# A change to a kernel

A Trainium2 kernel in raw Bass for eight cores. Each change is traced through the code before it is run; then its result is given, and at the end why.

## The inputs

The reference program's inputs, by name, type and shape, before any split over the cores:

~~~text
dense_ctx: float32 [2048, 16]
ids: int32 [2048, 32]
tbl_0: float32 [12500, 256]
tbl_1: float32 [1000, 256]
tbl_2: float32 [1250, 256]
tbl_3: float32 [12500, 256]
tbl_4: float32 [1250, 256]
tbl_5: float32 [1250, 256]
tbl_6: float32 [1000, 256]
tbl_7: float32 [12500, 256]
tbl_8: float32 [12500, 256]
tbl_9: float32 [1250, 256]
tbl_10: float32 [1250, 256]
tbl_11: float32 [1250, 256]
tbl_12: float32 [1250, 256]
tbl_13: float32 [1250, 256]
tbl_14: float32 [1250, 256]
tbl_15: float32 [1250, 256]
tbl_16: float32 [1250, 256]
tbl_17: float32 [12500, 256]
tbl_18: float32 [1000, 256]
tbl_19: float32 [1250, 256]
tbl_20: float32 [12500, 256]
tbl_21: float32 [12500, 256]
tbl_22: float32 [1250, 256]
tbl_23: float32 [1000, 256]
tbl_24: float32 [1000, 256]
tbl_25: float32 [1000, 256]
tbl_26: float32 [1250, 256]
tbl_27: float32 [1250, 256]
tbl_28: float32 [1000, 256]
tbl_29: float32 [1250, 256]
tbl_30: float32 [1250, 256]
tbl_31: float32 [1000, 256]
W_top1: float32 [512, 512]
b_top1: float32 [512]
W_top2: float32 [512, 256]
b_top2: float32 [256]
W_top3: float32 [256, 1]
~~~

## The kernel

This version passes the check below.

~~~python
from contextlib import ExitStack
import concourse.bass as bass
from concourse import mybir
P = 128
F32 = mybir.dt.float32
F32R = mybir.dt.float32r
I32 = mybir.dt.int32
U32 = mybir.dt.uint32
ALU = mybir.AluOpType
ACT = mybir.ActivationFunctionType
CORES = 8
N_FEAT = 32
DEPTH = 256
HALVES = DEPTH // P
N_DENSE = 16
TILES = 2
ROWS = TILES * P
LOOKED = (1, 6, 18, 23, 24, 25)
N_LOOK = len(LOOKED)
GATHERED = tuple(f for f in range(N_FEAT) if f not in LOOKED)
F = len(GATHERED)
SLOTS = GATHERED + LOOKED
ROW_TILES = 8
CHUNKS = 2 * N_LOOK
CHUNK_TILES = ROW_TILES // 2
GATHERS = ROWS * F // P
UNITS = GATHERS // 2
UNIT = 2 * P
LAST_UNIT = UNITS - 1
SPLIT_FROM = 1
SPLIT_CHUNK = 2 * SPLIT_FROM
PART_RING = 3
assert UNITS * UNIT == ROWS * F
X_RING = 28
PACE = 320
ONEHOT_RING = 4
STAGE_RING = 8
QUAD = P // N_FEAT
Q = P // QUAD
QUADS = TILES * Q
GROUP = 4
TILE_GROUPS = Q // GROUP
K_TILES = 4
B = 8
BLOCKS = ((8, 0), (16, 0), (24, 0), (24, 16))
SQUARES = (8, 24)
EARLY_BLOCKS, LATE_BLOCKS = (1, 2), (0, 3)
T_COLUMNS = (slice(16, 24), slice(24, 32), slice(0, 16))
T_PIECES = len(T_COLUMNS)
WARM_FIRST, WARM_IDS, WARM_LAST = 20, 14, 8
FIRST_CHUNKS = 3
LOOK_AT = {0: tuple(range(FIRST_CHUNKS)), **{step: (FIRST_CHUNKS + step - 1,) for step in range(1, CHUNKS - FIRST_CHUNKS + 1)}}
DOTS_FROM = CHUNKS - FIRST_CHUNKS
ONEHOTS_AHEAD = 2
QUADS_A_STEP = 5
def copied_at(step):
    if step < DOTS_FROM:
        return (step - 1,) if step > 0 else ()
    return (step - 1, step) if step == DOTS_FROM else (step,)
def quads_until(step):
    if step < DOTS_FROM:
        return 0
    whole = UNIT * min(step, UNITS) // F // QUAD
    return whole if step >= UNITS else min(whole, QUADS_A_STEP * (step - DOTS_FROM + 1))
HALF_QUADS = (UNIT * LAST_UNIT + P) // F // QUAD
assert QUADS - GROUP < HALF_QUADS < QUADS
GROUP_STARTS = (*range(0, QUADS, GROUP), HALF_QUADS, QUADS)
GROUPS = len(GROUP_STARTS) - 1
GROUPS_UNTIL_TILE = (TILE_GROUPS, GROUPS)
PAIR = 2 * N_FEAT
PAIRED_FROM = 15
def group_of(q):
    g = max(g for g in range(GROUPS) if GROUP_STARTS[g] <= q)
    return g, q - GROUP_STARTS[g], GROUP_STARTS[g + 1] - GROUP_STARTS[g]
def groups_until(step):
    return sum(end <= quads_until(step) for end in GROUP_STARTS[1:])
FIRST_DONE = next(step for step in range(UNITS) if quads_until(step) >= Q)
STAGES = (None, None, "turn", "layer1a", "layer1b", "layer2", "layer3")
FIRST_TILE_AT = {FIRST_DONE + k: what for k, what in enumerate(STAGES)}
LAYER1_PARTS = {"layer1a": (0, 1), "layer1b": (2, 3)}
def by_dve(u):
    if u <= DOTS_FROM:
        return u % 2 == 0
    if FIRST_DONE < u <= FIRST_DONE + 2:
        return False
    return u % 2 == 0 and u != LAST_UNIT
def copied_by_dve(u):
    return sum(by_dve(v) or v == LAST_UNIT for v in range(u))
def copied_by_act(u):
    return sum(not by_dve(v) for v in range(u))
def unit_spans(u, at=0, end=UNIT):
    spans = []
    while at < end:
        row, slot = divmod(UNIT * u + at, F)
        left = end - at
        if slot or left < F:
            piece = (at, row, 1, slot, min(F - slot, left))
        else:
            piece = (at, row, left // F, 0, F)
        spans.append(piece)
        at += piece[2] * piece[4]
    return spans
def row_places():
    return [(q // Q, Q * j + q % Q) for q in range(QUADS) for j in range(QUAD)]
def operand_rows():
    def row(a, b):
        i, m = sorted((SLOTS[a], SLOTS[b]))
        return i * (2 * N_FEAT - i - 1) // 2 + (m - i - 1)
    n_pairs = N_FEAT * (N_FEAT - 1) // 2
    rows = []
    for m0, i0 in BLOCKS:
        for m in range(m0, m0 + B):
            for i in range(i0, i0 + 2 * B):
                if m == i:
                    rows.append(n_pairs + B * SQUARES.index(m0) + m - m0)
                elif m0 <= i < m:
                    rows.append(row(i - B, m - B))
                else:
                    rows.append(row(i, m))
    assert sorted(rows) == list(range(n_pairs + N_DENSE))
    return rows
def build(nc, ids, ids_looked, joined, tables, dense, w1, b1, w2, b2, w3, y):
    H1, H2 = w1.shape[2], w2.shape[2]
    M1, M2 = H1 // P, H2 // P
    TABLE_P = tables[0].shape[0]
    TABLE_SPLIT = TABLE_P // 16 * 16
    with ExitStack() as ctx:
        def sb(name, shape, dt=F32):
            return ctx.enter_context(nc.sbuf_tensor(name, shape, dt))
        def ps(name, shape):
            return ctx.enter_context(nc.psum_tensor(name, shape, F32))
        def sem(name):
            return ctx.enter_context(nc.semaphore(name))
        ids_sb = sb("ids_sb", [P, 2, GATHERS], I32)
        rows_sb = sb("rows_sb", [P, GATHERS], U32)
        X = sb("X", [P, X_RING, DEPTH])
        pace = sb("pace", [P, PACE])
        XT = sb("XT", [P, HALVES, ROWS, N_FEAT])
        ids_row = XT[0:1, 0, 0:N_LOOK * ROWS // N_FEAT, :].bitcast(I32).rearrange("p b f -> p (b f)").rearrange("p (n r) -> p n r", n=N_LOOK)
        ids_f32 = sb("ids_f32", [1, N_LOOK, ROWS], F32R)
        ones = sb("ones", [1, P], F32R)
        ones_f32 = sb("ones_f32", [1, P])
        row_of = sb("row_of", [P, ROW_TILES])
        stage = [sb(f"stage{k}", [P, CHUNK_TILES, DEPTH]) for k in range(STAGE_RING)]
        def chunk_of(q):
            return stage[q % STAGE_RING][0:TABLE_P, :, :]
        onehot = [sb(f"onehot{k}", [P, CHUNK_TILES, ROWS], F32R) for k in range(ONEHOT_RING)]
        part_hi = [sb(f"part_hi{k}", [P, CHUNK_TILES, DEPTH], F32R) for k in range(PART_RING)]
        part_lo = [sb(f"part_lo{k}", [P, CHUNK_TILES, DEPTH], F32R) for k in range(PART_RING)]
        Z = sb("Z", [P, N_FEAT, Q])
        T = sb("T", [P, 2, N_FEAT, N_FEAT // 2])
        TT = sb("TT", [P, K_TILES, P])
        h1 = sb("h1", [P, M1, P])
        h2 = sb("h2", [P, M2, P])
        y_sb = sb("y_sb", [1, TILES, P])
        dense_sb = sb("dense_sb", [P, TILES, N_DENSE])
        w1_sb = sb("w1_sb", [P, K_TILES, H1])
        w2_sb = sb("w2_sb", [P, M1, H2])
        w3_sb = sb("w3_sb", [P, M2])
        b1_sb = sb("b1_sb", [P, M1])
        b2_sb = sb("b2_sb", [P, M2])
        ident = sb("ident", [P, P])
        below = sb("below", [P, B, B])
        xt_ps = [ps(f"xt_ps{k}", [P, HALVES, UNIT]) for k in range(2)]
        dots_ps = [ps(f"dots_ps{k}", [P, GROUP, P]) for k in range(2)]
        def turned_rows(u, h):
            return xt_ps[u % 2][:, h, :]
        def last_rows(e, h):
            if e == 0:
                return xt_ps[LAST_UNIT % 2][:, h, 0:P]
            return (xt_ps[1 - LAST_UNIT % 2][:, 0, 0:P], banks[0][:, 0, :])[h]
        banks = [ps(f"bank{k}", [P, 4, P]) for k in range(4)]
        look_ps = [[banks[h][:, 2 * k:2 * k + 2, :].rearrange("p a b -> p (a b)") for h in range(HALVES)] for k in range(2)]
        PAIR_TILES = CHUNK_TILES // 2
        x_ps = [banks[2 + b][:, :, :].rearrange("p (r a) d -> p r (a d)", r=PAIR_TILES) for b in range(2)]
        turn_banks = [banks[0:3], [xt_ps[0][:, :, :].rearrange("p h (k b) -> p (h k) b", b=P),
                                   dots_ps[0],
                                   xt_ps[1][:, :, :].rearrange("p h (k b) -> p (h k) b", b=P)]]
        TURNED_AT = {EARLY_BLOCKS[0]: (0, 0), EARLY_BLOCKS[1]: (1, 0), LATE_BLOCKS[0]: (2, 0), LATE_BLOCKS[1]: (2, 1)}
        H2_BANK = (0, 1)
        Y_BANK = 2
        WARM_BANK, WARM_BANK_EARLY = 3, 1
        ids_ps = [dots_ps[n // 2 % 2][:, 2 * (n % 2):2 * (n % 2) + 2, :].rearrange("p a b -> p (a b)") for n in range(N_LOOK)]
        ID_PAIRS = (N_LOOK + 1) // 2
        ids_landed = sem("ids_landed")
        ids_row_landed = sem("ids_row_landed")
        ids_f32_ready = sem("ids_f32_ready")
        ones_ready = sem("ones_ready")
        ids_spread = sem("ids_spread")
        chunk_landed = [sem(f"chunk_landed{q}") for q in range(CHUNKS)]
        dense_landed = sem("dense_landed")
        w1_landed = sem("w1_landed")
        w2_landed = sem("w2_landed")
        small_landed = sem("small_landed")
        gathered = [sem(f"gathered{g}") for g in range(GATHERS)]
        paced = sem("paced")
        rows_ready = sem("rows_ready")
        row_of_ready = sem("row_of_ready")
        onehot_ready = sem("onehot_ready")
        looked_up = sem("looked_up")
        hi_ready = sem("hi_ready")
        x_staged = sem("x_staged")
        lo_ready = sem("lo_ready")
        looked_stored = sem("looked_stored")
        ident_zeroed = sem("ident_zeroed")
        ident_ready = sem("ident_ready")
        below_ready = sem("below_ready")
        turned = sem("turned")
        xt_by_dve = sem("xt_by_dve")
        xt_by_act = sem("xt_by_act")
        dots_done = sem("dots_done")
        z_by_dve = sem("z_by_dve")
        z_by_act = sem("z_by_act")
        z_turned = sem("z_turned")
        squares_set = sem("squares_set")
        t_ready = sem("t_ready")
        c_turned = sem("c_turned")
        tt_by_dve = sem("tt_by_dve")
        tt_by_act = sem("tt_by_act")
        h1_summed = sem("h1_summed")
        h1_by_act = sem("h1_by_act")
        h1_by_dve = sem("h1_by_dve")
        h2_summed = sem("h2_summed")
        h2_by_act = sem("h2_by_act")
        h2_by_dve = sem("h2_by_dve")
        y_summed = sem("y_summed")
        y_ready = sem("y_ready")
        y_stored = sem("y_stored")
        block = ctx.enter_context(nc.Block())
        @block.sync
        def _(sp):
            def load_chunk(q):
                n, c = divmod(q, 2)
                if q >= STAGE_RING:
                    freed = q - STAGE_RING
                    if freed < SPLIT_CHUNK:
                        sp.wait_ge(looked_up, HALVES * (freed + 1))
                    else:
                        sp.wait_ge(x_staged, 2 * (freed - SPLIT_CHUNK + 1))
                for rows in (slice(0, TABLE_SPLIT), slice(TABLE_SPLIT, TABLE_P)):
                    sp.dma_start(stage[q % STAGE_RING][rows, :, :],
                                 tables[n][rows, CHUNK_TILES * c:CHUNK_TILES * (c + 1), :]).then_inc(chunk_landed[q], 16)
            sp.dma_start(ids_sb[:, :, :], ids).then_inc(ids_landed, 16)
            sp.dma_start(ids_row[:, :, :], ids_looked).then_inc(ids_row_landed, 16)
            for q in range(CHUNKS):
                load_chunk(q)
            sp.dma_start(dense_sb[:, :, :], dense).then_inc(dense_landed, 16)
            sp.dma_start(w1_sb[:, :, :], w1).then_inc(w1_landed, 16)
            sp.dma_start(w2_sb[:, :, :], w2).then_inc(w2_landed, 16)
            sp.dma_start(b1_sb[:, :], b1).then_inc(small_landed, 16)
            sp.dma_start(b2_sb[:, :], b2).then_inc(small_landed, 16)
            sp.dma_start(w3_sb[:, :], w3).then_inc(small_landed, 16)
            sp.wait_ge(y_ready, TILES)
            sp.dma_start(y, y_sb[:, :, :].rearrange("o t b -> o (t b)")).then_inc(y_stored, 16)
            sp.wait_ge(y_stored, 16)
        @block.gpsimd
        def _(pool):
            pool.iota(row_of[:, :], pattern=[[1, ROW_TILES]], base=0, channel_multiplier=ROW_TILES,
                      allow_small_or_imprecise_dtypes=True).then_inc(row_of_ready, 1)
            pool.memset(ones_f32[:, :], 1.0).then_inc(ones_ready, 1)
            pool.memset(ident[:, :], 0.0).then_inc(ident_zeroed, 1)
            pool.wait_ge(ident_zeroed, 1)
            pool.affine_select(out=ident[:, :], in_=ident[:, :], compare_op=ALU.not_equal, fill=1.0,
                               base=0, pattern=[[-1, P]], channel_multiplier=1).then_inc(ident_ready, 1)
            pool.memset(below[:, :, :], 1.0).then_inc(below_ready, 1)
            pool.wait_ge(below_ready, 1)
            pool.affine_select(out=below[:, :, :], in_=below[:, :, :], compare_op=ALU.is_gt, fill=0.0, base=0,
                               pattern=[[1, B], [-1, B]], channel_multiplier=0).then_inc(below_ready, 1)
            pool.wait_ge(rows_ready, 1)
            for g in range(GATHERS):
                if g > 0:
                    if g >= X_RING and g % 2 == 0:
                        pool.wait_ge(turned, (g - X_RING) // 2 + 1)
                    pool.memset(pace[:, :], 0.0).then_inc(paced, 1)
                    pool.wait_ge(paced, g)
                pool.indirect_dma_start(
                    X[:, g % X_RING, :], None, joined, bass.IndirectOffsetOnAxis(rows_sb[:, g:g + 1], 0)
                ).then_inc(gathered[g], 16)
        @block.tensor
        def _(pe):
            def wait_copied(u):
                if copied_by_dve(u):
                    pe.wait_ge(xt_by_dve, copied_by_dve(u))
                if copied_by_act(u):
                    pe.wait_ge(xt_by_act, copied_by_act(u))
            def turn_unit(u):
                if u >= 2:
                    wait_copied(u - 1)
                for e in range(2):
                    g = 2 * u + e
                    pe.wait_ge(gathered[g], 16)
                    for h in range(HALVES):
                        last = pe.transpose(turned_rows(u, h)[:, e * P:(e + 1) * P], X[:, g % X_RING, h * P:(h + 1) * P],
                                            ident[:, :])
                last.then_inc(turned, 1)
            def turn_half(e):
                if e == 0:
                    wait_copied(LAST_UNIT - 1)
                else:
                    wait_copied(LAST_UNIT)
                    pe.wait_ge(y_ready, 1)
                g = 2 * LAST_UNIT + e
                pe.wait_ge(gathered[g], 16)
                for h in range(HALVES):
                    last = pe.transpose(last_rows(e, h), X[:, g % X_RING, h * P:(h + 1) * P], ident[:, :])
                last.then_inc(turned, 1)
            def keep_warm(turns, bank):
                for _ in range(turns):
                    pe.transpose(banks[bank][:, 0, :], ident[:, :], ident[:, :])
            def spread_ids(pair):
                if pair >= 2:
                    pe.wait_ge(onehot_ready, 4 * (pair - 1))
                tables_left = min(2, N_LOOK - 2 * pair)
                pe.matmul(dots_ps[pair % 2][:, 0:2 * tables_left, :].rearrange("p a b -> p (a b)"), ones[:, :],
                          ids_f32[:, 2 * pair:2 * pair + tables_left, :].rearrange("p n b -> p (n b)"),
                          start=True, stop=True).then_inc(ids_spread, 1)
            def look_up(q):
                n, c = divmod(q, 2)
                pe.wait_ge(chunk_landed[q], 32)
                pe.wait_ge(onehot_ready, q + 1)
                if n < SPLIT_FROM:
                    for h in range(HALVES):
                        if c == 0 and n > 0:
                            pe.wait_ge(looked_stored, HALVES * (n - 1) + h + 1)
                        for r in range(CHUNK_TILES):
                            last = pe.matmul(look_ps[n % 2][h], chunk_of(q)[:, r, h * P:(h + 1) * P],
                                             onehot[q % ONEHOT_RING][0:TABLE_P, r, :].bitcast(F32),
                                             start=(c == 0 and r == 0), stop=(c == 1 and r == CHUNK_TILES - 1))
                        last.then_inc(looked_up, 1)
                    return
                at = q - SPLIT_CHUNK
                for part, ready, count in ((part_hi, hi_ready, at + 1), (part_lo, lo_ready, 2 * at + 2)):
                    pe.wait_ge(ready, count)
                    for h in range(HALVES):
                        if c == 0 and part is part_hi:
                            pe.wait_ge(looked_stored, HALVES * (n - 1) + h + 1)
                        for r in range(CHUNK_TILES):
                            last = pe.matmul(look_ps[n % 2][h], part[q % PART_RING][0:TABLE_P, r, h * P:(h + 1) * P],
                                             onehot[q % ONEHOT_RING][0:TABLE_P, r, :],
                                             start=(c == 0 and part is part_hi and r == 0),
                                             stop=(c == 1 and part is part_lo and r == CHUNK_TILES - 1))
                        if part is part_lo:
                            last.then_inc(looked_up, 1)
            def dots(first, end):
                for q in range(first, end):
                    g, place, size = group_of(q)
                    if q == 0:
                        pe.wait_ge(looked_stored, HALVES * N_LOOK)
                    if g >= 2 and place == 0:
                        pe.wait_ge(z_by_dve, g - 1)
                        pe.wait_ge(z_by_act, g - 1)
                    for h in range(HALVES):
                        if g >= PAIRED_FROM:
                            for p in range(QUAD // 2):
                                rows = XT[:, h, QUAD * q + 2 * p:QUAD * q + 2 * (p + 1), :].rearrange("p b f -> p (b f)")
                                last = pe.matmul(dots_ps[g % 2][PAIR * p:PAIR * (p + 1), place, 0:PAIR], rows, rows,
                                                 start=(h == 0), stop=(h == HALVES - 1))
                            continue
                        rows = XT[:, h, QUAD * q:QUAD * (q + 1), :].rearrange("p b f -> p (b f)")
                        last = pe.matmul(dots_ps[g % 2][:, place, :], rows, rows,
                                         start=(h == 0), stop=(h == HALVES - 1))
                    if place == size - 1:
                        last.then_inc(dots_done, 1)
            def turn_c(t, blocks):
                if t > 0:
                    pe.wait_ge(y_ready, t)
                for k in blocks:
                    bank, place = TURNED_AT[k]
                    m0, i0 = BLOCKS[k]
                    if k in EARLY_BLOCKS:
                        pe.wait_ge(z_turned, T_PIECES * t + EARLY_BLOCKS.index(k) + 1)
                    else:
                        pe.wait_ge(t_ready, t + 1)
                    pe.transpose(turn_banks[t][bank][:, place, :], T[:, i0 // (2 * B), m0:m0 + B, :].rearrange("p m i -> p (m i)"),
                                 ident[:, :]).then_inc(c_turned, 1)
            def layer1(t, m, blocks):
                for k in blocks:
                    if k in EARLY_BLOCKS:
                        pe.wait_ge(tt_by_act, len(EARLY_BLOCKS) * t + EARLY_BLOCKS.index(k) + 1)
                    else:
                        pe.wait_ge(tt_by_dve, t + 1)
                    last = pe.matmul(banks[m][:, m, :], w1_sb[:, k, m * P:(m + 1) * P], TT[:, k, :],
                                     start=(k == EARLY_BLOCKS[0]), stop=(k == LATE_BLOCKS[-1]))
                if LATE_BLOCKS[-1] in blocks:
                    last.then_inc(h1_summed, 1)
            def layer2(t):
                for k in range(M1):
                    if k == 0:
                        pe.wait_ge(h1_by_dve, M1 // 2 * t + 1)
                    pe.wait_ge((h1_by_act, h1_by_dve)[k % 2], M1 // 2 * t + k // 2 + 1)
                    for m in range(M2):
                        last = pe.matmul(banks[H2_BANK[m]][:, m, :], w2_sb[:, k, m * P:(m + 1) * P], h1[:, k, :],
                                         start=(k == 0), stop=(k == M1 - 1))
                        if k == M1 - 1:
                            last.then_inc(h2_summed, 1)
            def layer3(t):
                for k in range(M2):
                    pe.wait_ge((h2_by_act, h2_by_dve)[k], t + 1)
                    last = pe.matmul(banks[Y_BANK][0:1, 3, :], w3_sb[:, k:k + 1], h2[:, k, :],
                                     start=(k == 0), stop=(k == M2 - 1))
                last.then_inc(y_summed, 1)
            pe.wait_ge(ident_ready, 1)
            keep_warm(WARM_FIRST, WARM_BANK_EARLY)
            for pair in range(2):
                pe.wait_ge(ids_f32_ready, pair + 2)
                spread_ids(pair)
            keep_warm(WARM_IDS, WARM_BANK_EARLY)
            for step in range(UNITS):
                for q in LOOK_AT.get(step, ()):
                    look_up(q)
                    if q % 4 == 3 and q // 4 + 2 < ID_PAIRS:
                        spread_ids(q // 4 + 2)
                if step != LAST_UNIT:
                    turn_unit(step)
                else:
                    turn_half(0)
                if quads_until(step) > quads_until(step - 1):
                    wait_copied(step)
                    dots(quads_until(step - 1), quads_until(step))
                what = FIRST_TILE_AT.get(step)
                if what == "turn":
                    turn_c(0, EARLY_BLOCKS + LATE_BLOCKS)
                if what == "layer1a":
                    pe.wait_ge(w1_landed, 16)
                    pe.wait_ge(w2_landed, 16)
                    pe.wait_ge(small_landed, 48)
                for m in LAYER1_PARTS.get(what, ()):
                    layer1(0, m, EARLY_BLOCKS + LATE_BLOCKS)
                if what == "layer2":
                    layer2(0)
                if what == "layer3":
                    layer3(0)
            pe.wait_ge(xt_by_dve, copied_by_dve(LAST_UNIT) + 1)
            dots(quads_until(UNITS - 1), HALF_QUADS)
            turn_half(1)
            pe.wait_ge(xt_by_dve, copied_by_dve(LAST_UNIT) + 2)
            pe.wait_ge(xt_by_act, copied_by_act(UNITS))
            dots(HALF_QUADS, QUADS)
            keep_warm(WARM_LAST, WARM_BANK)
            turn_c(TILES - 1, EARLY_BLOCKS)
            for k in EARLY_BLOCKS:
                for m in range(M1):
                    layer1(TILES - 1, m, (k,))
                    if k == EARLY_BLOCKS[1] and m == 0:
                        turn_c(TILES - 1, LATE_BLOCKS)
            for m in range(M1):
                layer1(TILES - 1, m, LATE_BLOCKS)
            layer2(TILES - 1)
            layer3(TILES - 1)
        def copy_turned(engine_copy, u):
            for at, row, rows, slot, slots in unit_spans(u):
                done = engine_copy(XT[:, :, row:row + rows, slot:slot + slots],
                                   xt_ps[u % 2][:, :, at:at + rows * slots].rearrange("p h (b f) -> p h b f", f=slots))
            return done
        def copy_last_turned(engine_copy, e, h):
            for at, row, rows, slot, slots in unit_spans(LAST_UNIT, e * P, (e + 1) * P):
                done = engine_copy(XT[:, h, row:row + rows, slot:slot + slots],
                                   last_rows(e, h)[:, at - e * P:at - e * P + rows * slots].rearrange("p (b f) -> p b f", f=slots))
            return done
        def copy_dots(engine_copy, g, samples):
            first, size = GROUP_STARTS[g] % Q, GROUP_STARTS[g + 1] - GROUP_STARTS[g]
            for j in samples:
                lanes = slice(N_FEAT * j, N_FEAT * (j + 1))
                at = N_FEAT * (j % 2) if g >= PAIRED_FROM else N_FEAT * j
                done = engine_copy(Z[lanes, :, first:first + size].rearrange("p m q -> p q m"),
                                   dots_ps[g % 2][lanes, 0:size, at:at + N_FEAT])
            return done
        @block.vector
        def _(dve):
            def make_onehot(q):
                n, c = divmod(q, 2)
                if c == 0:
                    dve.wait_ge(ids_spread, n // 2 + 1)
                if q >= ONEHOT_RING:
                    dve.wait_ge(looked_up, HALVES * (q - ONEHOT_RING + 1))
                rows = row_of[0:TABLE_P, CHUNK_TILES * c:CHUNK_TILES * (c + 1)].rearrange("p (r o) -> p r o", o=1)
                each = ids_ps[n][0:TABLE_P, :].rearrange("p (o b) -> p o b", o=1)
                shape = [TABLE_P, CHUNK_TILES, ROWS]
                dve.tensor_tensor(onehot[q % ONEHOT_RING][0:TABLE_P, :, :], each.broadcast_to(shape), rows.broadcast_to(shape),
                                  ALU.is_equal).then_inc(onehot_ready, 1)
            def make_lo(q):
                at = q - SPLIT_CHUNK
                if at >= PART_RING:
                    dve.wait_ge(looked_up, HALVES * (q - PART_RING + 1))
                dve.wait_ge(hi_ready, at + 1)
                for b in range(2):
                    tiles = slice(PAIR_TILES * b, PAIR_TILES * (b + 1))
                    dve.wait_ge(x_staged, 2 * at + b + 1)
                    dve.tensor_tensor(part_lo[q % PART_RING][0:TABLE_P, tiles, :], x_ps[b][0:TABLE_P],
                                      part_hi[q % PART_RING][0:TABLE_P, tiles, :].bitcast(F32),
                                      ALU.subtract).then_inc(lo_ready, 1)
            def group_dots(g):
                dve.wait_ge(dots_done, g + 1)
                copy_dots(dve.tensor_copy, g, range(0, QUAD // 2)).then_inc(z_by_dve, 1)
            def turn_z(t):
                dve.wait_ge(z_by_dve, GROUPS_UNTIL_TILE[t])
                dve.wait_ge(z_by_act, GROUPS_UNTIL_TILE[t])
                if t > 0:
                    dve.wait_ge(c_turned, K_TILES * t)
                for columns in T_COLUMNS:
                    dve.transpose(T[:, :, columns, :].rearrange("p c m i -> p m c i"), Z[:, columns, :]).then_inc(z_turned, 1)
                if t == 0:
                    dve.wait_ge(below_ready, 2)
                    dve.wait_ge(dense_landed, 16)
                dve.wait_ge(z_turned, T_PIECES * (t + 1))
                def square(m):
                    return T[:, m // (2 * B), m:m + B, m % (2 * B):m % (2 * B) + B]
                for m in SQUARES:
                    done = dve.copy_predicated(square(m), below[:, :, :].bitcast(U32), square(m - B))
                done.then_inc(squares_set, 1)
                dve.wait_ge(squares_set, t + 1)
                for s, m in enumerate(SQUARES):
                    half = T[:, m // (2 * B), :, :].rearrange("p m i -> p (m i)")
                    at = m * 2 * B + m % (2 * B)
                    diagonal = half[:, at:at + (B - 1) * (2 * B + 1) + 1:2 * B + 1]
                    done = dve.tensor_copy(diagonal, dense_sb[:, t, B * s:B * s + B])
                done.then_inc(t_ready, 1)
            def operand(t):
                dve.wait_ge(c_turned, K_TILES * (t + 1))
                dve.tensor_copy(TT[:, 0:K_TILES:3, :], turn_banks[t][2][:, 0:2, :]).then_inc(tt_by_dve, 1)
            def relu1(t, m):
                dve.wait_ge(h1_summed, M1 * t + m + 1)
                dve.tensor_scalar(h1[:, m, :], banks[m][:, m, :], b1_sb[:, m:m + 1], 0.0,
                                  ALU.add, ALU.max).then_inc(h1_by_dve, 1)
            def relu2(t):
                m = 1
                dve.wait_ge(h2_summed, M2 * t + m + 1)
                dve.tensor_scalar(h2[:, m, :], banks[H2_BANK[m]][:, m, :], b2_sb[:, m:m + 1], 0.0,
                                  ALU.add, ALU.max).then_inc(h2_by_dve, 1)
            dve.wait_ge(ids_landed, 16)
            dve.tensor_tensor(rows_sb[:, :], ids_sb[:, 0, :], ids_sb[:, 1, :], ALU.add).then_inc(rows_ready, 1)
            dve.wait_ge(row_of_ready, 1)
            for q in range(ONEHOT_RING):
                make_onehot(q)
            for step in range(UNITS):
                for q in LOOK_AT.get(step, ()):
                    if ONEHOT_RING <= q + ONEHOTS_AHEAD < CHUNKS:
                        make_onehot(q + ONEHOTS_AHEAD)
                    if q >= SPLIT_CHUNK:
                        make_lo(q)
                for u in copied_at(step):
                    if by_dve(u):
                        dve.wait_ge(turned, u + 1)
                        copy_turned(dve.tensor_copy, u).then_inc(xt_by_dve, 1)
                if step == LAST_UNIT:
                    dve.wait_ge(turned, UNITS)
                    for h in range(HALVES):
                        done = copy_last_turned(dve.tensor_copy, 0, h)
                    done.then_inc(xt_by_dve, 1)
                for g in range(groups_until(step - 1), groups_until(step)):
                    group_dots(g)
                    if g == TILE_GROUPS - 1:
                        turn_z(0)
                what = FIRST_TILE_AT.get(step)
                if what == "turn":
                    operand(0)
                if what == "layer1a":
                    dve.wait_ge(small_landed, 48)
                for m in LAYER1_PARTS.get(what, ()):
                    if m % 2 == 1:
                        relu1(0, m)
                if what == "layer2":
                    relu2(0)
            dve.wait_ge(turned, UNITS + 1)
            copy_last_turned(dve.tensor_copy, 1, 0).then_inc(xt_by_dve, 1)
            for g in range(groups_until(UNITS - 1), GROUPS):
                group_dots(g)
            turn_z(TILES - 1)
            operand(TILES - 1)
            for m in range(1, M1, 2):
                relu1(TILES - 1, m)
            relu2(TILES - 1)
        @block.scalar
        def _(act):
            def copy(dst, src):
                return act.activation(dst, src, ACT.Copy)
            def make_hi(q):
                at = q - SPLIT_CHUNK
                act.wait_ge(chunk_landed[q], 32)
                if at >= PART_RING:
                    act.wait_ge(looked_up, HALVES * (q - PART_RING + 1))
                copy(part_hi[q % PART_RING][0:TABLE_P], chunk_of(q)).then_inc(hi_ready, 1)
                for b in range(2):
                    if at > 0:
                        act.wait_ge(lo_ready, 2 * (at - 1) + b + 1)
                    copy(x_ps[b][0:TABLE_P], chunk_of(q)[:, PAIR_TILES * b:PAIR_TILES * (b + 1), :]).then_inc(x_staged, 1)
            def store_looked(n):
                for h in range(HALVES):
                    act.wait_ge(looked_up, HALVES * (2 * n + 1) + h + 1)
                    copy(XT[:, h, :, F + n], look_ps[n % 2][h]).then_inc(looked_stored, 1)
            def group_dots(g):
                act.wait_ge(dots_done, g + 1)
                if g == TILE_GROUPS:
                    act.wait_ge(z_turned, T_PIECES)
                copy_dots(copy, g, range(QUAD // 2, QUAD)).then_inc(z_by_act, 1)
            def operand(t):
                for e, k in enumerate(EARLY_BLOCKS):
                    act.wait_ge(c_turned, K_TILES * t + e + 1)
                    copy(TT[:, k, :], turn_banks[t][e][:, 0, :]).then_inc(tt_by_act, 1)
            def relu1(t, m):
                act.wait_ge(h1_summed, M1 * t + m + 1)
                act.activation(h1[:, m, :], banks[m][:, m, :], ACT.Relu,
                               bias=b1_sb[:, m:m + 1]).then_inc(h1_by_act, 1)
            def relu2(t):
                m = 0
                act.wait_ge(h2_summed, M2 * t + m + 1)
                act.activation(h2[:, m, :], banks[H2_BANK[m]][:, m, :], ACT.Relu,
                               bias=b2_sb[:, m:m + 1]).then_inc(h2_by_act, 1)
            def out(t):
                act.wait_ge(y_summed, t + 1)
                copy(y_sb[:, t, :], banks[Y_BANK][0:1, 3, :]).then_inc(y_ready, 1)
            act.wait_ge(ones_ready, 1)
            copy(ones[:, :], ones_f32[:, :]).then_inc(ids_f32_ready, 1)
            act.wait_ge(ids_row_landed, 16)
            for tables_of in (slice(0, 2), slice(2, N_LOOK)):
                copy(ids_f32[:, tables_of, :], ids_row[:, tables_of, :]).then_inc(ids_f32_ready, 1)
            for step in range(UNITS):
                for q in LOOK_AT.get(step, ()):
                    if q >= SPLIT_CHUNK:
                        make_hi(q)
                    if q > 0 and q % 2 == 0:
                        store_looked(q // 2 - 1)
                for u in copied_at(step):
                    if u == DOTS_FROM:
                        store_looked(N_LOOK - 1)
                    if u != LAST_UNIT and not by_dve(u):
                        act.wait_ge(turned, u + 1)
                        copy_turned(copy, u).then_inc(xt_by_act, 1)
                for g in range(groups_until(step - 1), groups_until(step)):
                    group_dots(g)
                what = FIRST_TILE_AT.get(step)
                if what == "turn":
                    operand(0)
                if what == "layer1a":
                    act.wait_ge(small_landed, 48)
                for m in LAYER1_PARTS.get(what, ()):
                    if m % 2 == 0:
                        relu1(0, m)
                if what == "layer2":
                    relu2(0)
                if what == "layer3":
                    out(0)
            act.wait_ge(turned, UNITS + 1)
            copy_last_turned(copy, 1, 1).then_inc(xt_by_act, 1)
            for g in range(groups_until(UNITS - 1), GROUPS):
                group_dots(g)
            operand(TILES - 1)
            for m in range(0, M1, 2):
                relu1(TILES - 1, m)
            relu2(TILES - 1)
            out(TILES - 1)
def kernel(**inputs):
    import numpy as np
    import concourse.bacc as bacc
    from concourse.bass_utils import run_bass_kernel_spmd
    nc = bacc.Bacc("TRN2", target_bir_lowering=False, num_devices=1)
    per_core = [{} for _ in range(CORES)]
    def given(name, parts):
        parts = [np.ascontiguousarray(a) for a in parts]
        for arrays, a in zip(per_core, parts):
            arrays[name] = a
        return nc.dram_tensor(name, parts[0].shape, mybir.dt.from_np(parts[0].dtype), kind="ExternalInput").ap()
    def same(name, a):
        return given(name, [np.ascontiguousarray(a)] * CORES)
    joined = [np.asarray(inputs[f"tbl_{f}"]) for f in GATHERED]
    before = np.cumsum([0] + [t.shape[0] for t in joined[:-1]]).astype(np.int32)
    def pairs(a):
        return a.reshape(GATHERS, P).T
    ids_in = np.asarray(inputs["ids"])
    assert ids_in.shape[0] == CORES * ROWS
    ids = ids_in[:, list(GATHERED)].reshape(CORES, ROWS, F)
    before = pairs(np.broadcast_to(before, (ROWS, F)))
    ids = given("ids", [np.stack([pairs(ids[c]), before], axis=1) for c in range(CORES)])
    ids_looked = given("ids_looked", list(ids_in[:, list(LOOKED)].reshape(CORES, ROWS, N_LOOK).transpose(0, 2, 1)[:, None]))
    joined = same("joined", np.concatenate(joined, axis=0))
    tables = [np.asarray(inputs[f"tbl_{f}"]) for f in LOOKED]
    tables = [same(f"tbl_{f}", t.reshape(-1, ROW_TILES, DEPTH)) for f, t in zip(LOOKED, tables)]
    tile, lane = np.array(row_places()).T
    dense_in = np.asarray(inputs["dense_ctx"]).reshape(CORES, ROWS, N_DENSE)
    dense = np.empty((CORES, P, TILES, N_DENSE), dense_in.dtype)
    dense[:, lane, tile] = dense_in
    dense = given("dense_ctx", list(dense))
    def by_partition(w):
        return w.reshape(-1, P, w.shape[1]).transpose(1, 0, 2)
    w1 = same("w1", by_partition(np.asarray(inputs["W_top1"])[operand_rows()]))
    b1 = same("b1", np.asarray(inputs["b_top1"]).reshape(-1, P).T)
    w2 = same("w2", by_partition(np.asarray(inputs["W_top2"])))
    b2 = same("b2", np.asarray(inputs["b_top2"]).reshape(-1, P).T)
    w3 = same("w3", np.asarray(inputs["W_top3"]).reshape(-1, P).T)
    y = nc.dram_tensor("y", (1, ROWS), F32, kind="ExternalOutput").ap()
    build(nc, ids, ids_looked, joined, tables, dense, w1, b1, w2, b2, w3, y)
    result = run_bass_kernel_spmd(nc, per_core, core_ids=list(range(CORES)))
    y = np.stack([r["y"][0] for r in result.results])
    return y[:, tile * P + lane].reshape(-1, 1)
~~~

## The check

Each version is built for the chip and then run in the instruction-level simulator with its race detector on. The run must end, and the outputs must be finite and agree with the reference within bounds. A version can fail by a data race, a semaphore race, a deadlock, NaN or inf, wrong values, a read of memory that it has not written, or a refusal by the build. The simulator fills memory that was never written with NaN and refuses most reads of bytes that still belong to an earlier tile. The race detector takes semaphore waits and drains, with what follows from them, as order. Queue order serves between TensorE's matmuls and transposes, except in the row-tile case below; on another engine it does not order a compute instruction's write after an earlier compute instruction's read, whatever the distance. It also counts as data races, when nothing orders them, two engines on one PSUM bank and 32-partition quadrant, reads included; two matmuls from different row tiles of one tiling mode into one bank and quadrant; and two Pool instructions in which different Q7 cores both read or both write the same 16 partitions, the cores being counted from each operand's start partition. A wait on an engine's compute instruction covers its earlier compute instructions. Most reads of SBUF or PSUM bytes last written under another tensor's name are refused, padding included.

## Change 1, to the kernel above

~~~diff
--- before.py
+++ after.py
@@ -47,7 +47,8 @@
 EARLY_BLOCKS, LATE_BLOCKS = (1, 2), (0, 3)
 T_COLUMNS = (slice(16, 24), slice(24, 32), slice(0, 16))
 T_PIECES = len(T_COLUMNS)
-WARM_FIRST, WARM_IDS, WARM_LAST = 20, 14, 8
+WARM_FIRST, WARM_IDS = 20, 14
+LAYER2_AT_TURN = 1
 FIRST_CHUNKS = 3
 LOOK_AT = {0: tuple(range(FIRST_CHUNKS)), **{step: (FIRST_CHUNKS + step - 1,) for step in range(1, CHUNKS - FIRST_CHUNKS + 1)}}
 DOTS_FROM = CHUNKS - FIRST_CHUNKS
@@ -75,7 +76,7 @@
 def groups_until(step):
     return sum(end <= quads_until(step) for end in GROUP_STARTS[1:])
 FIRST_DONE = next(step for step in range(UNITS) if quads_until(step) >= Q)
-STAGES = (None, None, "turn", "layer1a", "layer1b", "layer2", "layer3")
+STAGES = (None, None, "turn", "layer1a", "layer1b")
 FIRST_TILE_AT = {FIRST_DONE + k: what for k, what in enumerate(STAGES)}
 LAYER1_PARTS = {"layer1a": (0, 1), "layer1b": (2, 3)}
 def by_dve(u):
@@ -151,7 +152,7 @@
         T = sb("T", [P, 2, N_FEAT, N_FEAT // 2])
         TT = sb("TT", [P, K_TILES, P])
         h1 = sb("h1", [P, M1, P])
-        h2 = sb("h2", [P, M2, P])
+        h2 = sb("h2", [P, TILES, M2, P])
         y_sb = sb("y_sb", [1, TILES, P])
         dense_sb = sb("dense_sb", [P, TILES, N_DENSE])
         w1_sb = sb("w1_sb", [P, K_TILES, H1])
@@ -177,9 +178,13 @@
                                    dots_ps[0],
                                    xt_ps[1][:, :, :].rearrange("p h (k b) -> p (h k) b", b=P)]]
         TURNED_AT = {EARLY_BLOCKS[0]: (0, 0), EARLY_BLOCKS[1]: (1, 0), LATE_BLOCKS[0]: (2, 0), LATE_BLOCKS[1]: (2, 1)}
-        H2_BANK = (0, 1)
-        Y_BANK = 2
-        WARM_BANK, WARM_BANK_EARLY = 3, 1
+        H2_PLACES = (((2, 0), (3, 0)), ((0, 0), (1, 1)))
+        def h2_ps(t, m):
+            bank, place = H2_PLACES[t][m]
+            return banks[bank][:, place, :]
+        def y_ps(t):
+            return banks[2][0:1, (1, 3)[t], :]
+        WARM_BANK_EARLY = 1
         ids_ps = [dots_ps[n // 2 % 2][:, 2 * (n % 2):2 * (n % 2) + 2, :].rearrange("p a b -> p (a b)") for n in range(N_LOOK)]
         ID_PAIRS = (N_LOOK + 1) // 2
         ids_landed = sem("ids_landed")
@@ -298,7 +303,7 @@
                     wait_copied(LAST_UNIT - 1)
                 else:
                     wait_copied(LAST_UNIT)
-                    pe.wait_ge(y_ready, 1)
+                    pe.wait_ge(h1_by_act, 1)
                 g = 2 * LAST_UNIT + e
                 pe.wait_ge(gathered[g], 16)
                 for h in range(HALVES):
@@ -362,8 +367,6 @@
                     if place == size - 1:
                         last.then_inc(dots_done, 1)
             def turn_c(t, blocks):
-                if t > 0:
-                    pe.wait_ge(y_ready, t)
                 for k in blocks:
                     bank, place = TURNED_AT[k]
                     m0, i0 = BLOCKS[k]
@@ -383,20 +386,20 @@
                                      start=(k == EARLY_BLOCKS[0]), stop=(k == LATE_BLOCKS[-1]))
                 if LATE_BLOCKS[-1] in blocks:
                     last.then_inc(h1_summed, 1)
-            def layer2(t):
-                for k in range(M1):
+            def layer2(t, ks):
+                for k in ks:
                     if k == 0:
                         pe.wait_ge(h1_by_dve, M1 // 2 * t + 1)
                     pe.wait_ge((h1_by_act, h1_by_dve)[k % 2], M1 // 2 * t + k // 2 + 1)
                     for m in range(M2):
-                        last = pe.matmul(banks[H2_BANK[m]][:, m, :], w2_sb[:, k, m * P:(m + 1) * P], h1[:, k, :],
+                        last = pe.matmul(h2_ps(t, m), w2_sb[:, k, m * P:(m + 1) * P], h1[:, k, :],
                                          start=(k == 0), stop=(k == M1 - 1))
                         if k == M1 - 1:
                             last.then_inc(h2_summed, 1)
             def layer3(t):
                 for k in range(M2):
                     pe.wait_ge((h2_by_act, h2_by_dve)[k], t + 1)
-                    last = pe.matmul(banks[Y_BANK][0:1, 3, :], w3_sb[:, k:k + 1], h2[:, k, :],
+                    last = pe.matmul(y_ps(t), w3_sb[:, k:k + 1], h2[:, t, k, :],
                                      start=(k == 0), stop=(k == M2 - 1))
                 last.then_inc(y_summed, 1)
             pe.wait_ge(ident_ready, 1)
@@ -426,17 +429,14 @@
                     pe.wait_ge(small_landed, 48)
                 for m in LAYER1_PARTS.get(what, ()):
                     layer1(0, m, EARLY_BLOCKS + LATE_BLOCKS)
-                if what == "layer2":
-                    layer2(0)
-                if what == "layer3":
-                    layer3(0)
             pe.wait_ge(xt_by_dve, copied_by_dve(LAST_UNIT) + 1)
             dots(quads_until(UNITS - 1), HALF_QUADS)
             turn_half(1)
+            layer2(0, range(0, LAYER2_AT_TURN))
             pe.wait_ge(xt_by_dve, copied_by_dve(LAST_UNIT) + 2)
             pe.wait_ge(xt_by_act, copied_by_act(UNITS))
             dots(HALF_QUADS, QUADS)
-            keep_warm(WARM_LAST, WARM_BANK)
+            layer2(0, range(LAYER2_AT_TURN, M1))
             turn_c(TILES - 1, EARLY_BLOCKS)
             for k in EARLY_BLOCKS:
                 for m in range(M1):
@@ -445,7 +445,8 @@
                         turn_c(TILES - 1, LATE_BLOCKS)
             for m in range(M1):
                 layer1(TILES - 1, m, LATE_BLOCKS)
-            layer2(TILES - 1)
+            layer2(TILES - 1, range(M1))
+            layer3(0)
             layer3(TILES - 1)
         def copy_turned(engine_copy, u):
             for at, row, rows, slot, slots in unit_spans(u):
@@ -525,7 +526,7 @@
             def relu2(t):
                 m = 1
                 dve.wait_ge(h2_summed, M2 * t + m + 1)
-                dve.tensor_scalar(h2[:, m, :], banks[H2_BANK[m]][:, m, :], b2_sb[:, m:m + 1], 0.0,
+                dve.tensor_scalar(h2[:, t, m, :], h2_ps(t, m), b2_sb[:, m:m + 1], 0.0,
                                   ALU.add, ALU.max).then_inc(h2_by_dve, 1)
             dve.wait_ge(ids_landed, 16)
             dve.tensor_tensor(rows_sb[:, :], ids_sb[:, 0, :], ids_sb[:, 1, :], ALU.add).then_inc(rows_ready, 1)
@@ -559,14 +560,13 @@
                 for m in LAYER1_PARTS.get(what, ()):
                     if m % 2 == 1:
                         relu1(0, m)
-                if what == "layer2":
-                    relu2(0)
             dve.wait_ge(turned, UNITS + 1)
             copy_last_turned(dve.tensor_copy, 1, 0).then_inc(xt_by_dve, 1)
             for g in range(groups_until(UNITS - 1), GROUPS):
                 group_dots(g)
             turn_z(TILES - 1)
             operand(TILES - 1)
+            relu2(0)
             for m in range(1, M1, 2):
                 relu1(TILES - 1, m)
             relu2(TILES - 1)
@@ -604,11 +604,11 @@
             def relu2(t):
                 m = 0
                 act.wait_ge(h2_summed, M2 * t + m + 1)
-                act.activation(h2[:, m, :], banks[H2_BANK[m]][:, m, :], ACT.Relu,
+                act.activation(h2[:, t, m, :], h2_ps(t, m), ACT.Relu,
                                bias=b2_sb[:, m:m + 1]).then_inc(h2_by_act, 1)
             def out(t):
                 act.wait_ge(y_summed, t + 1)
-                copy(y_sb[:, t, :], banks[Y_BANK][0:1, 3, :]).then_inc(y_ready, 1)
+                copy(y_sb[:, t, :], y_ps(t)).then_inc(y_ready, 1)
             act.wait_ge(ones_ready, 1)
             copy(ones[:, :], ones_f32[:, :]).then_inc(ids_f32_ready, 1)
             act.wait_ge(ids_row_landed, 16)
@@ -636,19 +636,17 @@
                 for m in LAYER1_PARTS.get(what, ()):
                     if m % 2 == 0:
                         relu1(0, m)
-                if what == "layer2":
-                    relu2(0)
-                if what == "layer3":
-                    out(0)
             act.wait_ge(turned, UNITS + 1)
             copy_last_turned(copy, 1, 1).then_inc(xt_by_act, 1)
             for g in range(groups_until(UNITS - 1), GROUPS):
                 group_dots(g)
             operand(TILES - 1)
+            relu2(0)
             for m in range(0, M1, 2):
                 relu1(TILES - 1, m)
             relu2(TILES - 1)
-            out(TILES - 1)
+            for t in range(TILES):
+                out(t)
 def kernel(**inputs):
     import numpy as np
     import concourse.bacc as bacc
~~~

### Trace

1. Hunks in order.
 - `WARM_LAST` goes; `LAYER2_AT_TURN = 1` arrives.
 - `STAGES` loses "layer2" and "layer3".
 - `h2` becomes `[P, TILES, M2, P]`.
 - `H2_PLACES`/`h2_ps` put tile 0 in bank 2 place 0 and bank 3 place 0, and tile 1 in bank 0 place 0 and bank 1 place 1. `y_ps` is bank 2, place 1 for tile 0 and place 3 for tile 1.
 - `turn_half(1)` waits on `h1_by_act >= 1` instead of `y_ready >= 1`.
 - `turn_c` loses its `y_ready` wait.
 - `layer2(t, ks)` and `layer3` use the new places.
 - On PE, tile 0's layer 2 moves to after `turn_half(1)` (k=0) and after the last dots (k=1..3). `layer3(0)` moves to just before `layer3(1)`. `keep_warm(WARM_LAST)` goes.
 - DVE and ACT run `relu2(0)` after `operand(1)`; ACT runs `out(0)` and `out(1)` at the end.

2. Constants. F=26, GATHERS=52, UNITS=26, LAST_UNIT=25, QUADS=64, DOTS_FROM=9. `quads_until`: step 9 gives 5, 14 gives 30, 15 gives 35, 25 gives 61. So FIRST_DONE=15, "turn" is at 17, "layer1a" at 18, "layer1b" at 19. HALF_QUADS=6528//26//4=62, so GROUPS=17; group 15 is quads 60–61 and group 16 is quads 62–63. `LAYER1_PARTS` covers m=0..3, so M1=4; `h2_by` pairs give M2=2.

3. Space and operands. The named SBUF tensors add up to about 205,616 bytes per partition with the larger `h2` (1 KiB growth). The Trainium skill gives about 208 KiB (212,992 bytes) usable, so over 7 KiB is left. All new operands are fp32 PSUM or SBUF views with unit step; `h2[:, t, k, :]` is written by relu2(t) before layer3(t) reads it. Closed.

4. Does `turn_half(1)` still find its targets free? It writes `xt_ps[0][:, 0, 0:P]` and `banks[0][:, 0, :]`. `wait_copied(25)` covers unit 24's copy out of `xt_ps[0]`. In bank 0 the last readers are ACT's operand(0) and then relu1(0,0), which is ACT's first `h1_by_act` increment. `pe.wait_ge(h1_by_act, 1)` closes it, since tile 0's layer 2 no longer uses bank 0.

5. Does layer2(0, k=0) meet a reader in banks 2 or 3? relu1(0,2) on ACT reads bank 2 and relu1(0,3) on DVE reads bank 3, both at step 19, while k=0 waits only for `h1_by_dve >= 1` and `h1_by_act >= 1`. PE already passed `wait_copied(25)`, which includes ACT's unit 23 and DVE's unit 24; these are later than step 19 on those engines, and a wait covers an engine's earlier instructions. operand(0)'s read of bank 2 is earlier still. Closed.

6. Does the split accumulation survive? k=0 starts both banks; then come dots of group 16 into `dots_ps[0]`; then k=1..3 with no start. Nothing from PE enters banks 2 or 3 between. The bits that `start` cleared belong to tile 0's layer-1 results, already read. For k=2 and k=3 the waits are 2 and 2, both met by step 19's relu1. The values add up.

7. Is `h1` overwritten early? relu1(1,m) waits `h1_summed >= 4+m+1`, from layer1(1,·), issued after layer2(0) on PE. Matmuls complete in program order, so the wait covers layer2(0)'s reads of `h1`.

8. Does `turn_c(1)` need the lost `y_ready` wait? Block 1 writes `xt_ps[0]`, block 2 `dots_ps[0]`, blocks 0 and 3 `xt_ps[1]`. PE waited for `copied_by_dve(25)+2` and `copied_by_act(26)`, so both `xt_ps` banks and bank 0 are read out. Group 16 in `dots_ps[0]` is read by DVE and ACT; `turn_z(1)` waits for 17 on `z_by_dve` and `z_by_act` before `z_turned` reaches 4. Closed.

9. Next place: tile 1's layer 1 against relu2(0). After layer2(0), PE runs `turn_c(1, EARLY_BLOCKS)` and then, for k=1, layer1(1,0), the late turns, and layer1(1,1..3); then k=2; then LATE. The outputs are `banks[m][:, m, :]`, so m=2 writes bank 2 place 2 and m=3 writes bank 3 place 3, on all 128 partitions. ACT's order is operand(1) e=0 (`tt_by_act` 3), e=1 (`tt_by_act` 4), then relu2(0), which reads `banks[2][:, 0, :]`.

10. What orders ACT's read of bank 2 with PE's writes? relu2(0) waits only for `h2_summed >= 1`, already reached by layer2(0, k=3) before any layer1(1). PE's layer1(1,2) waits for `tt_by_act >= 3` at k=1 and `>= 4` at k=2; both increments precede relu2(0) on ACT, so neither covers it. PE first waits for `h2_by_act` in layer3(0), far later. Is there an indirect order? The LATE pass waits for `tt_by_dve >= 2`, which follows from `c_turned` and owes nothing to relu2(0). So nothing orders layer1(1,2) with relu2(0) in bank 2, either way. The columns differ (place 0 against 2), but the Trainium skill states that a collision goes by bank and 32-partition quadrant, not by address.

11. Same question on DVE. operand(1) increments `tt_by_dve` to 2; relu2(0) then reads `banks[3][:, 0, :]`. PE's LATE layer1(1,3) waits on exactly that `tt_by_dve >= 2` and writes bank 3; its early passes wait on ACT only. No wait on `h2_by_dve` stands before them. This is a second unordered pair, and both sides are released by nearly the same event.

12. Tail. layer2(1) writes bank 0 place 0 and bank 1 place 1; its k=0 waits (`h1_by_dve >= 3`, `h1_by_act >= 3`) cover relu1(1,1) and relu1(1,0). layer3(0) writes bank 2 after `h1_by_act >= 4` and `h2_by_act >= 1`, so relu1(1,2) and relu2(0) are done. layer3(1) then writes `banks[2][0:1, 3, :]` after `h2_by_act >= 2` and `h2_by_dve >= 2`, while `out(0)` on ACT, after relu2(1), reads `banks[2][0:1, 1, :]` on `y_summed >= 1`. No wait of layer3(1) covers `out(0)`: a third bank conflict in quadrant 0.

13. Deadlock? layer2(0) needs only step-19 results; relu2(0) needs only layer2(0); layer3(0) needs relu2(0), which follows operand(1); SP waits for two `y_ready`. No cycle appears.

14. Weighing. Values, memory, space and progress hold. The faults are orderings: layer1(1,2) against ACT's relu2(0) in bank 2 is met first, then layer1(1,3) against DVE's relu2(0) in bank 3, then layer3(1) against `out(0)` in bank 2. None depends on a particular schedule to be unordered, and the detector counts two engines on one bank and quadrant. The forecast is a data race through a PSUM bank conflict.

Verdict before the run: it fails with a data race (chance of passing: 3 in 100).

### Result

The version failed with a data race.

~~~text
PsumBankConflict: PSUM bank conflict (core 0): PE WRITE(bank2) and the earlier Activation READ(bank2) both use PSUM bank 6, partitions 0-31, and nothing orders them: the earlier instruction is Activation instruction #126 and engine PE is only synchronized with Activation instructions through #124.
Prior Instruction I-1627 : ACT Activation wait:S[h2_summed]>=1 out=[dt.float32@h2_set:[[512, 128], [1, 128]]] in=[dt.float32@bank2_set:[[512, 128], [1, 128]], dt.float32@b2_sb_set:[[2, 128], [1, 1]], 1, 0] func=ActivationFunctionType.Relu  update:S[h2_by_act]++1
Current Instruction I-1122 :  PE Matmult wait:S[tt_by_act]>=3 out=[dt.float32@bank2_set+256:[[512, 128], [1, 128]]] in=[dt.float32@TT_set+128:[[512, 128], [1, 128]], dt.float32@w1_sb_set+768:[[2048, 128], [1, 128]]] start_tensor_calc=True stop_tensor_calc=False tile_size=(128, 128) tile_position=(0, 0) 
~~~

## Trying a fix

Step 10 found it: `tt_by_act` >= 3, `w1_sb_set+768` and `bank2_set+256` identify layer1(1,2) at k=1; Activation #126, reading `bank2`, is relu2(0). PE needs both relu2(0) completions; early relu2(0) avoids deadlock against the late turns. Step 12's slip gets a separate y bank.

~~~diff
--- before.py
+++ after.py
@@ -184,5 +184,5 @@
             return banks[bank][:, place, :]
         def y_ps(t):
-            return banks[2][0:1, (1, 3)[t], :]
+            return banks[(2, 3)[t]][0:1, 1, :]
         WARM_BANK_EARLY = 1
         ids_ps = [dots_ps[n // 2 % 2][:, 2 * (n % 2):2 * (n % 2) + 2, :].rearrange("p a b -> p (a b)") for n in range(N_LOOK)]
@@ -439,4 +439,6 @@
             layer2(0, range(LAYER2_AT_TURN, M1))
             turn_c(TILES - 1, EARLY_BLOCKS)
+            pe.wait_ge(h2_by_act, 1)
+            pe.wait_ge(h2_by_dve, 1)
             for k in EARLY_BLOCKS:
                 for m in range(M1):
@@ -565,7 +567,7 @@
             for g in range(groups_until(UNITS - 1), GROUPS):
                 group_dots(g)
+            relu2(0)
             turn_z(TILES - 1)
             operand(TILES - 1)
-            relu2(0)
             for m in range(1, M1, 2):
                 relu1(TILES - 1, m)
@@ -641,6 +643,6 @@
             for g in range(groups_until(UNITS - 1), GROUPS):
                 group_dots(g)
+            relu2(0)
             operand(TILES - 1)
-            relu2(0)
             for m in range(0, M1, 2):
                 relu1(TILES - 1, m)
~~~

The two waits order tile 1's layer 1 behind both reads of banks 2 and 3. Each relu2(0) needs only layer2(0), issued before those waits, so no cycle forms. layer3(1) now writes bank 3, whose last reader relu1(1,3) is covered by `h1_by_dve` >= 4, while out(0) reads bank 2. Space does not change. The remaining risk is a pair that the first conflict hid, such as one around the split layer 2; none shows in the code. Chance of passing: 92 in 100.

The patched version passed the check.

The run confirms that the three bank conflicts are gone in the simulator; the patched version was not run on a chip. The patch cures the fault, but both new waits repeat order: `z_turned` covers DVE's moved relu2(0), `tt_by_act` ACT's. It gives up starting `turn_z(1)` before `layer2(0)` ends. "early relu2(0) avoids deadlock" holds on DVE only: ACT's `operand(1)` needs only the early turns. No hunk was tested alone.

## Why change 1 failed

Any two accesses by different engines to the same PSUM bank and 32-partition quadrant, reads included, need an order, whatever the columns; here they are a read and a PE write. The rule is the check's and the Trainium skill's. Before the change, `layer3(0)`'s waits on `h2_by_act` and `h2_by_dve`, ahead of `turn_half(1)`, supplied it, and `y_ready` repeated it: PE waited on it before `turn_half(1)` and `turn_c`, and `out(0)` follows both reads.

A chip can be harmed: the skill gives `PSUM_COLLISION`, status 1004 and wrong read data where the accesses overlap (not run).

The trace in hindsight. The forecast was right, and step 10 decided it. Step 9 is false in "for k=1, layer1(1,0), the late turns, and layer1(1,1..3)": `EARLY_BLOCKS[1]` is 2, so all four m run at k=1, and the late turns come after `layer1(1, 0)` at k=2. The finding does not depend on it. The recounted numbers hold: 205,616 bytes, 17 groups, H1 = 512. The failing run shows only the bank 2 pair with `relu2(0)`. The bank 3 pair of step 11 and the `out(0)` pair of step 12 follow from the code, were not reported by a run, and are absent from the patched version. No step rested on left-out lines.

To carry over. When an accumulation moves to another PSUM bank and its reader moves later, list every later PE write to that bank, any columns, and find before the first something that orders it after that reader, such as a wait on the reader's own increment, on that of a later compute instruction or drain of its engine, or on another engine's instruction that is itself ordered after the reader. Other engines' accesses to that bank need the same check. If such a wait is added, check that the reader does not sit behind work that PE issues after it.
